# A change to a kernel

A Trainium2 kernel in raw Bass for eight cores. Each change is traced through the code before it is run; then its result is given, and at the end why.

## The inputs

From the reference program:

~~~python
kernel_name = 'mk_seq_preln_d1_jaxref_2048_32a997'
def setup_inputs(seed: int = 0):
    np.random.seed(seed)
    _w = jnp.asarray
    def _L0_attn_setup():
        import jax, jax.numpy as jnp
        import numpy as np
        D_MODEL = 2048
        D_INNER = 4096
        LN_EPS = 1e-05
        key = jax.random.key(seed)
        k1, k2, k3, k4 = jax.random.split(key, 4)
        B, S = (2, 4096)
        x = jax.random.normal(k1, (B, S, D_MODEL), dtype=jnp.float32)
        gamma = jnp.ones((D_MODEL,), dtype=jnp.float32)
        beta = jnp.zeros((D_MODEL,), dtype=jnp.float32)
        W_in = jax.random.normal(k2, (2 * D_INNER, D_MODEL), dtype=jnp.float32) * 0.02
        W_out = jax.random.normal(k3, (D_MODEL, D_INNER), dtype=jnp.float32) * 0.02
        dt_min, dt_max = (0.001, 0.1)
        dt = jax.random.uniform(k4, (D_INNER,), dtype=jnp.float32) * (dt_max - dt_min) + dt_min
        return {'x': x, 'gamma': gamma, 'beta': beta, 'W_in': W_in, 'W_out': W_out, 'dt': dt}
    _L0_attn_in = _L0_attn_setup()
    def _L0_ffn_setup():
        import jax, jax.numpy as jnp
        import numpy as np
        DIM = 2048
        HID = 5632
        ZERO_POINT = 128.0
        def _qlinear(x, wq, scale):
            W = (wq.astype(jnp.float32) - ZERO_POINT) * scale[:, None]
            return jnp.einsum('bsd,hd->bsh', x, W)
        key = jax.random.key(seed)
        ks = jax.random.split(key, 7)
        B, S = (4, 2048)
        sg = jax.random.uniform(ks[1], (HID,)) * (0.02 / np.sqrt(DIM)) + 0.0001
        su = jax.random.uniform(ks[3], (HID,)) * (0.02 / np.sqrt(DIM)) + 0.0001
        sd = jax.random.uniform(ks[5], (DIM,)) * (0.02 / np.sqrt(HID)) + 0.0001
        return {'x': jax.random.normal(ks[0], (B, S, DIM), dtype=jnp.float32), 'wq_gate': jax.random.randint(ks[2], (HID, DIM), 0, 256, dtype=jnp.int32), 's_gate': sg, 'wq_up': jax.random.randint(ks[4], (HID, DIM), 0, 256, dtype=jnp.int32), 's_up': su, 'wq_down': jax.random.randint(ks[6], (DIM, HID), 0, 256, dtype=jnp.int32), 's_down': sd}
    _L0_ffn_in = _L0_ffn_setup()
    _d = {
        "L0_attn_x": _L0_attn_in["x"],
        "L0_attn_gamma": _L0_attn_in["gamma"],
        "L0_attn_beta": _L0_attn_in["beta"],
        "L0_attn_W_in": _L0_attn_in["W_in"],
        "L0_attn_W_out": _L0_attn_in["W_out"],
        "L0_attn_dt": _L0_attn_in["dt"],
        "L0_ffn_wq_gate": _L0_ffn_in["wq_gate"],
        "L0_ffn_s_gate": _L0_ffn_in["s_gate"],
        "L0_ffn_wq_up": _L0_ffn_in["wq_up"],
        "L0_ffn_s_up": _L0_ffn_in["s_up"],
        "L0_ffn_wq_down": _L0_ffn_in["wq_down"],
        "L0_ffn_s_down": _L0_ffn_in["s_down"],
    }
    _x0 = _d["L0_attn_x"]
    _d["L0_attn_x"] = jax.random.normal(jax.random.fold_in(jax.random.key(seed), 1), (4, 8192, 2048), dtype=_x0.dtype)
    del _x0
    return _d
~~~

## The kernel

This version passes the check below. Parts that the changes do not touch are left out, as marked.

~~~python
import contextlib
import numpy as np
import concourse.bass as bass
import concourse.mybir as mybir
from concourse.bass_utils import run_bass_kernel_spmd
from concourse.alu_op_type import AluOpType as OP
F32 = mybir.dt.float32
BF16 = mybir.dt.bfloat16
F16 = mybir.dt.float16
I32 = mybir.dt.int32
AF = mybir.ActivationFunctionType
AX = mybir.AxisListType.X
NCORES = 8
TPC = 4096
NB = 4
T = 1024
HT = 512
D = 2048
ND = 16
NE = 16
NM = 8
NGU = 22
EPS = 1e-5
GROUPS = []
for _b in range(NB):
    for _p in range(2):
        GROUPS += [("in", _b, _p, _i) for _i in range(NE)]
        GROUPS += [("out", _b, _p, _i) for _i in range(NM)]
for _b in range(NB):
    for _p in range(2):
        GROUPS += [("gu", _b, _p, _i) for _i in range(NGU)]
        GROUPS += [("dn", _b, _p, _i) for _i in range(NM)]
NG = len(GROUPS)
KIND = [g[0] for g in GROUPS]
PH2 = [g[0] in ("gu", "dn") for g in GROUPS]
KC = [11 if g[0] == "dn" else 8 for g in GROUPS]
def ordinals(kinds):
    out, count = [], 0
    for k in KIND:
# ... lines 40 to 42 left out
IN_NO = ordinals(("in",))
GU_NO = ordinals(("gu",))
R_NO = ordinals(("out", "dn"))
STAGE_NO = ordinals(())
_s = -1
for _n, _g in enumerate(GROUPS):
    if _g[3] == 0 and _g[0] in ("in", "gu"):
        _s += 1
    STAGE_NO[_n] = _s
RING = 21504
def ring_place(n):
    kind, b, pt, i = GROUPS[n]
# ... lines 55 to 59 left out
    if kind == "gu":
# ... lines 61 to 64 left out
LO = [ring_place(n)[0] for n in range(NG)]
PLACE = [ring_place(n)[1] for n in range(NG)]
HI = [LO[n] + 7 * KC[n] * 128 for n in range(NG)]
FLIP = [GROUPS[n][0] == "gu" and GROUPS[n][2] == 1 for n in range(NG)]
# ... lines 69 to 71 left out
    over = [m for m in range(max(0, n - 6), n) if LO[m] < hi and lo < HI[m]]
    return over[-1] if over else -1
FREE = [freed_by(n, slab_at(n, 0), slab_at(n, 0) + 4 * KC[n] * 128) for n in range(NG)]
FREE_S = [freed_by(n, slab_at(n, 4), slab_at(n, 4) + 3 * KC[n] * 128) for n in range(NG)]
W_COUNT = []
_c = [0] * 8
for _n in range(NG):
    _c[PLACE[_n]] += 1
    W_COUNT.append(16 * _c[PLACE[_n]])
LATE = [FREE[n] >= 0 and FREE[n] == n - 2 for n in range(NG)]
R_BUF, R_USE, R_PRIOR = [], [], []
_users = [[], [], []]
for _n in range(NG):
    _k = GROUPS[_n][3] % (3 if KIND[_n] == "out" else 2)
    R_BUF.append(_k)
    R_USE.append(len(_users[_k]))
    R_PRIOR.append(_users[_k][-1] if _users[_k] else -1)
    if KIND[_n] in ("out", "dn"):
        _users[_k].append(_n)
def pass_at(n):
    kind, b, pt, i = GROUPS[n]
    if kind == "out" and i == 0:
        kind, i = "in", NE
    if kind == "in":
        if b < NB - 1:
            return ("x", b + 1, i) if pt == 1 else None
        return ("f" if pt == 1 else "m", 0, i)
# ... lines 99 to 104 stand in the diff
    xt_in = nc.dram_tensor("xt", [NB, ND, 128, T], F32, kind="ExternalInput")
    winq = nc.dram_tensor("winq", [32, 128, 4096], F32, kind="ExternalInput")
    woutq = nc.dram_tensor("woutq", [2, NM, 128, 4096], F32, kind="ExternalInput")
    wguq = nc.dram_tensor("wguq", [44, 128, 4096], I32, kind="ExternalInput")
    wdnq = nc.dram_tensor("wdnq", [2, NM, 128, 5632], I32, kind="ExternalInput")
    cst_in = nc.dram_tensor("cst", [128, 136], F32, kind="ExternalInput")
    idm_in = nc.dram_tensor("idm", [128, 128], F32, kind="ExternalInput")
    dtr_in = nc.dram_tensor("dtr", [4096], F32, kind="ExternalInput")
    out_hbm = nc.dram_tensor("out", [NB, ND, 128, T], F32, kind="ExternalOutput")
    xs = nc.dram_tensor("xs", [NB, ND, 128, T], F32, kind="Internal")
    xa_s = nc.dram_tensor("xa_s", [NB, 4, 128, 4096], BF16, kind="Internal")
    xf_s = nc.dram_tensor("xf_s", [NB, 4, 128, 4096], F16, kind="Internal")
    wout_s = nc.dram_tensor("wout_s", [2, NM, 128, 4096], BF16, kind="Internal")
    wdn_s = nc.dram_tensor("wdn_s", [2, NM, 128, 5632], F16, kind="Internal")
    row1_s = nc.dram_tensor("row1_s", [NB, 5, T], F32, kind="Internal")
    row2_s = nc.dram_tensor("row2_s", [NB, 2, T], F32, kind="Internal")
    with contextlib.ExitStack() as st:
        def sb(name, shape, dt):
            return st.enter_context(nc.sbuf_tensor(name, shape, dt))
        X = sb("X", [128, 7 * 8 * HT], BF16)
        H = sb("H", [128, 7 * 11 * HT], BF16)
        ring = sb("ring", [128, RING], BF16)
        e12 = sb("e12", [128, 2048], F32)
        e3 = sb("e3", [128, HT], F32)
        rr = sb("rr", [128, 4096], F32)
        ch0 = sb("ch0", [128, T], F32)
# ... lines 131 to 141 left out
        bank_a = [st.enter_context(nc.psum_tensor(f"pa{i}", [128, HT], F32)) for i in range(3)]
        bank_b = [st.enter_context(nc.psum_tensor(f"pb{i}", [128, HT], F32)) for i in range(2)]
        bank_c = [st.enter_context(nc.psum_tensor(f"pc{i}", [128, HT], F32)) for i in range(2)]
        bank_s = st.enter_context(nc.psum_tensor("ps", [128, HT], F32))
        sems = []
        def sem(name):
            s = st.enter_context(nc.semaphore("s_" + name))
            sems.append(s)
            return s
        s_p = [None] + [sem(f"p{k}") for k in range(1, 8)]
        s_lnst = sem("lnst")
        s_e1, s_e2, s_e3 = sem("e1"), sem("e2"), sem("e3")
        s_g1, s_sz, s_sg, s_sil = sem("g1"), sem("sz"), sem("sg"), sem("sil")
        s_sqr, s_aff, s_rt1, s_rt2, s_dtexp, s_x0, s_rowe = (sem("sqr"), sem("aff"), sem("rt1"), sem("rt2"),
                                                             sem("dtexp"), sem("x0"), sem("rowe"))
        s_tr = sem("tr")
        s_c11, s_c12, s_c22, s_ss, s_sub = sem("c11"), sem("c12"), sem("c22"), sem("ss"), sem("sub128")
        s_t, s_h, s_ht, s_h1 = sem("t"), sem("h"), sem("ht"), sem("h1")
        s_re12, s_re3, s_r21 = sem("re12"), sem("re3"), sem("r21")
        s_xt, s_bn, s_step, s_v1, s_v2, s_cols, s_cols2 = (sem("xt"), sem("bn"), sem("step"), sem("v1"), sem("v2"),
                                                           sem("cols"), sem("cols2"))
        s_dtmin, s_dtw, s_py = sem("dtmin"), sem("dtw"), sem("py")
        s_d, s_xm, s_sx, s_sq2, s_xn2, s_pre = sem("d"), sem("xm"), sem("sx"), sem("sq2"), sem("xn2"), sem("pre")
        s_zc, s_gc, s_rmu = sem("zc"), sem("gc"), sem("rmu")
        s_w = [sem(f"w{i}") for i in range(8)]
        s_wb = [None, None, None, sem("wb3"), sem("wb4")]
# ... lines 168 to 177 stand in the diff
        s_pch = [sem(f"pch{i}") for i in range(4)]
        gam, bet, sdc = cst[:, 0:16], cst[:, 16:32], cst[:, 32:48]
        sgc, suc = cst[:, 48:92], cst[:, 92:136]
        def hf(lo, hi):
            return H[:, 2 * lo:2 * hi].bitcast(F32)
        z, sz = hf(14336, 15360), hf(15360, 16384)
        g, sg = hf(16384, 17408), hf(17408, 18432)
        z1, z2 = hf(14336, 14848), hf(14848, 15360)
        sz1, sz2 = hf(15360, 15872), hf(15872, 16384)
        g1, g2 = hf(16384, 16896), hf(16896, 17408)
        ch1 = hf(18688, 19712)
        r1p = hf(16384, 17408)
# ... lines 190 to 201 stand in the diff
            if b == 0:
                return rr[:, 3072 + (k % 2) * HT:3072 + (k % 2 + 1) * HT].bitcast(F16)
            return H[:, 31744 + (k % 2) * 1024:31744 + (k % 2 + 1) * 1024].bitcast(F16)
        def sum_bufs(b):
            return (ch1, ch0[:, :]) if b == 0 else (hf(15872, 16896), ch1)
        def pass_no(kind, b):
            if kind == "x":
                return b - 1
            return 3 + 2 * b + (kind == "f")
        def store_no(kind, b):
            return b - 1 if kind == "x" else 3 + b
# ... lines 213 to 220 left out
        def x_part(ph2, pos, lo, hi):
            v = X[:, pos * 4096 + lo * HT: pos * 4096 + hi * HT]
            return v.bitcast(F16) if ph2 else v
        def h_part(kc, pos, lo, hi):
            return H[:, (pos * kc + lo) * HT:(pos * kc + hi) * HT]
        def h_pair(kc, q, c):
            both = H[:, 2 * q * kc * HT:(2 * q + 2) * kc * HT]
            return both.rearrange("p (h c t) -> p h c t", h=2, c=kc)[:, :, c, :]
        def x_pair(c):
            both = X[:, 2 * (c // 8) * 4096:(2 * (c // 8) + 2) * 4096]
            return both.rearrange("p (h c t) -> p h c t", h=2, c=8)[:, :, c % 8, :]
        def halves(v):
            return v.rearrange("p (h t) -> p h t", h=2)
        def r_of(n):
            return R_BUF[n]
        def wait_fetched(E, n):
# ... lines 237 to 244 stand in the diff
            q = k // 8
            v = t[b, 2 * q:2 * q + 2].rearrange("h p (c t) -> c p h t", c=8)
            return v[k % 8]
        def load_room(E, n):
            if FREE[n] >= 0:
                E.wait_ge(s_p[3], FREE[n] + 1)
                E.wait_ge(s_p[4], FREE[n] + 1)
        def bank_a_room(E, m):
            if KIND[m] == "in":
                E.wait_ge(s_g1, IN_NO[m] + 1)
            elif KIND[m] == "gu":
                E.wait_ge(s_h1, GU_NO[m] + 1)
            else:
                E.wait_ge(s_r21, R_NO[m] + 1)
# ... lines 259 to 267 left out
        def d_count(kind, b):
            return ND * pass_no(kind, b)
        def h_total(n):
            kc, s = KC[n], STAGE_NO[n]
# ... lines 272 to 278 left out
        def tensor_program(E):
            def chain(n, p, bank, k, pos, start, early=None, last=None):
                kc, kind = KC[n], KIND[n]
                lo, hi = (0, kc) if early is None else ((0, kc - 1) if early else (kc - 1, kc))
                for c in range(lo, hi):
                    if last is not None and c == kc - 1:
                        E.wait_ge(*last)
                    if kind == "in" or kind == "gu":
                        mv = x_part(kind == "gu", pos, c, c + 1)
# ... lines 288 to 295 left out
            def consumer(n):
                return KIND[n] in ("out", "dn")
            def fresh_x(n):
                kind, b, pt, i = GROUPS[n]
                return i == 0 and pt == 0 and kind in ("in", "gu")
            def p1(n):
# ... lines 302 to 310 left out
                elif fresh_x(n):
                    E.wait_ge(s_xq[0], 16 * xround(n))
                if i == 0 and consumer(n):
                    s = STAGE_NO[n]
                    E.wait_ge(s_h, h_raw(s) + (8 if kind == "out" else 22))
                chain(n, 1, bank_a[n % 3], 0, 0, True)
            def p2(n, early=None):
# ... lines 318 to 324 left out
                elif fresh_x(n):
                    E.wait_ge(s_xq[2], 16 * xround(n))
                if GROUPS[n][3] == 0 and consumer(n):
                    E.wait_ge(s_h, h_raw(STAGE_NO[n] + 1) - (1 if KIND[n] == "out" else 2))
                    last = (s_h, h_raw(STAGE_NO[n] + 1))
# ... lines 330 to 367 left out
            def token_sums(b):
                E.wait_ge(s_sq2, ND * b + ND)
                for j in range(16):
                    src = sum_bufs(b)[j // 8]
                    mm = E.matmul(bank_s[:, j:j + 1], src[:, (j % 8) * 128:(j % 8 + 1) * 128], ones[:, :],
                                  start=True, stop=True)
                mm.then_inc(s_lnst, 1)
# ... lines 375 to 385 left out
            for n in range(NG):
# ... lines 387 to 392 left out
                if kind == "gu" and pt == 0 and b < NB - 1:
# ... lines 394 to 411 left out
                elif i == 1 and kind == "out":
# ... lines 413 to 417 left out
                elif i == 0 and n == 0:
# ... lines 419 to 426 left out
                elif kind in ("out", "dn"):
# ... lines 428 to 442 left out
                    if n + 1 < NG:
# ... lines 444 to 454 left out
        _k = 0
        for _m in range(NG):
            if KIND[_m] == "gu":
                _k += 1
                SUB_A[_m] = SUB_B[_m] = _k
            elif KIND[_m] == "dn":
                _k += 2
                SUB_A[_m], SUB_B[_m] = _k - 1, _k
        def vector_program(E):
# ... lines 464 to 469 left out
            def prep_first(n):
                if KIND[n] == "gu":
                    E.wait_ge(s_w[PLACE[n]], W_COUNT[n])
                    E.tensor_single_scalar(slabs(n, 0, 4), slabs(n, 0, 4), -128.0, OP.add).then_inc(s_sub, 1)
                elif KIND[n] == "dn":
                    E.wait_ge(s_w[PLACE[n]], W_COUNT[n])
                    E.tensor_single_scalar(slab(n, 0), slab(n, 0), -128.0, OP.add).then_inc(s_sub, 1)
            def prep_rest(n):
                if KIND[n] == "dn":
# ... lines 479 to 506 left out
            def first_stats(b, part):
# ... lines 508 to 510 left out
                elif part == 1:
# ... lines 512 to 514 left out
                elif part == 2:
# ... lines 516 to 523 left out
                elif part == 3:
# ... lines 525 to 536 left out
            def second_stats(b, part):
                m2, c3 = mvb[:, 0:8], nt[:, 16:24]
                if part == 0:
                    E.wait_ge(s_lnst, b + 1)
# ... lines 541 to 550 left out
                elif part == 1:
# ... lines 552 to 558 left out
            def piece(v, hh):
                settle()
                for j in range(2):
                    step(E.bn_stats(bnb[:, 6 * (2 * hh + j):6 * (2 * hh + j + 1)], v[:, j * HT:(j + 1) * HT]))
# ... lines 563 to 565 left out
            def x_sum(r, j):
# ... lines 567 to 574 left out
                elif j == 1:
# ... lines 576 to 579 left out
                elif j == 2:
# ... lines 581 to 586 left out
            def h_sums(n, s, i):
                kc = 8 if KIND[n] == "in" else 11
# ... lines 589 to 591 left out
                if KIND[n] == "in":
# ... lines 593 to 599 left out
                if c == 7 and KIND[n] == "gu" and GROUPS[n][1] < NB - 1:
                    nb = GROUPS[n][1] + 1
                    if GROUPS[n][2] == 0:
                        E.wait_ge(s_lnst, nb + 1)
                    else:
                        E.wait_ge(s_xst[0], 16 * (8 * store_no("f", nb) + 8))
                        E.wait_ge(s_xst[1], 16 * (8 * store_no("f", nb) + 8))
                E.tensor_tensor(hp(5, c), hp(3, c), hp(4, c), OP.subtract).then_inc(s_ht, 1)
                E.tensor_tensor(hp(1, c), hp(3, c), hp(1, c), OP.subtract).then_inc(s_ht, 1)
                E.wait_ge(s_ht, base + kc + 3 * c + 1)
                E.tensor_tensor(hp(6, c), hp(2, c), hp(5, c), OP.subtract).then_inc(s_ht, 1)
            def last_quarter(n):
                lo, b_c = e12_of(n) + HT, bank_c[n % 2]
                E.wait_ge(s_p[3], n + 1)
                E.wait_ge(s_e2, n + 1)
# ... lines 615 to 620 stand in the diff
                    E.wait_ge(s_re12, R_NO[n] + 1)
                    if KIND[n] == "out":
                        E.tensor_tensor(v, b_c[:, :], v, OP.add).then_inc(s_c12, 1)
                    else:
                        m = GROUPS[n][3]
                        E.scalar_tensor_tensor(v, b_c[:, :], sdc[:, m:m + 1], v, OP.mult, OP.add).then_inc(s_c12, 1)
            def gate_in(n):
                kind, b, pt, i = GROUPS[n]
                k = IN_NO[n]
                E.wait_ge(s_sg, k + 1)
                E.tensor_tensor(sg, g, sg, OP.mult).then_inc(s_t, 1)
                E.wait_ge(s_sz, k + 1)
                E.tensor_tensor(sz, z, sz, OP.mult).then_inc(s_t, 1)
                E.wait_ge(s_t, 2 * k + 2)
                e = pt * NE + i
                E.scalar_tensor_tensor(h_pair(8, i // 8, i % 8), halves(sz), dtw[:, e:e + 1], halves(sg),
                                       OP.mult, OP.mult).then_inc(s_h, 1)
                h_sums(n, STAGE_NO[n], i)
            def gate_gu(n):
# ... lines 640 to 642 left out
                E.wait_ge(s_sil, GU_NO[n] + 1)
                E.wait_ge(s_p[4], n + 1)
                E.scalar_tensor_tensor(h_part(11, 2 * q, c, c + 1), bank_a[n % 3][:, :], suc[:, t:t + 1], gu_s1,
                                       OP.mult, OP.mult).then_inc(s_h1, 1)
                E.wait_ge(s_h1, GU_NO[n] + 1)
                E.sem_inc(s_h, 1)
                E.scalar_tensor_tensor(h_part(11, 2 * q + 1, c, c + 1), e3[:, :], suc[:, t:t + 1], gu_s2,
                                       OP.mult, OP.mult).then_inc(s_h, 1)
                h_sums(n, STAGE_NO[n], i)
            def first_quarter(n):
                lo, b_b = e12_of(n), bank_b[n % 2]
                E.wait_ge(s_p[2], n + 1)
# ... lines 655 to 661 stand in the diff
                                    OP.add).then_inc(s_c11, 1)
                    return
                kind, b, pt, m = GROUPS[n]
                v = R[r_of(n)][:, 0:HT]
                wait_fetched(E, n)
                if kind == "dn" and pt == 0:
                    E.wait_ge(s_rmu, NM * b + m + 1)
                if kind == "out":
                    E.tensor_tensor(v, b_b[:, :], v, OP.add).then_inc(s_c11, 1)
                else:
                    E.scalar_tensor_tensor(v, b_b[:, :], sdc[:, m:m + 1], v, OP.mult, OP.add).then_inc(s_c11, 1)
            def second_row(n):
                b_c = bank_c[n % 2]
                E.wait_ge(s_p[5], n + 1)
                if KIND[n] in ("in", "gu"):
                    E.wait_ge(s_e3, n + 1)
                    E.tensor_tensor(g2 if KIND[n] == "in" else e3[:, :], b_c[:, :], e3[:, :],
# ... lines 679 to 681 left out
                v = R[r_of(n)][:, 1536:2048]
# ... lines 683 to 686 left out
            def add_e12(n):
                lo = e12_of(n)
                v = R[r_of(n)][:, 0:1024]
                E.wait_ge(s_e2, n + 1)
                E.wait_ge(s_c11, n + 1)
                E.tensor_tensor(v, v, e12[:, lo:lo + 1024], OP.add).then_inc(s_re12, 1)
            def add_e3(n):
                v = R[r_of(n)][:, 1536:2048]
# ... lines 695 to 697 left out
            def add_c21(n):
                kind, b, pt, m = GROUPS[n]
                v = R[r_of(n)][:, 1024:1536]
# ... lines 701 to 706 left out
            def run_pass(n):
                kind, b, k = pass_at(n)
                if kind == "m":
                    SX, SQ = sum_bufs(b)
                    if k >= 1:
                        v = pass_buf("m", b, k - 1)
                        E.wait_ge(s_sqr, ND * b + k)
                        if k == 1:
                            E.tensor_copy(SQ, v).then_inc(s_sq2, 1)
                        else:
                            E.wait_ge(s_sq2, ND * b + k - 1)
                            E.tensor_tensor(SQ, SQ, v, OP.add).then_inc(s_sq2, 1)
                    if k == ND:
                        return
# ... lines 721 to 727 stand in the diff
                        E.tensor_copy(SX, v).then_inc(s_sx, 1)
                    else:
                        E.wait_ge(s_sx, ND * b + k)
                        E.tensor_tensor(SX, SX, v, OP.add).then_inc(s_sx, 1)
                    return
                if k == ND:
                    return
# ... lines 735 to 741 stand in the diff
                    E.tensor_tensor(v, v, tab[1], OP.mult).then_inc(s_xm, 1)
                    return
                if b == 0 and k < 2:
                    wait_kept(E, n - k - 1)
                E.wait_ge(s_xst[k % 2], 16 * (8 * store_no("f", b) + k // 2))
                E.tensor_tensor(stage_buf("f", b, k), v, tab[1], OP.mult).then_inc(s_xn2, 1)
            def prescale(n):
                kind, b, pt, i = GROUPS[n]
                if i == 0:
                    E.wait_ge(s_r1p, 16 * (b + 1))
                wait_fetched(E, n)
                v = R[r_of(n)]
                E.tensor_tensor(v[:, 0:1024], v[:, 0:1024], r1p, OP.mult)
                E.tensor_tensor(v[:, 1024:2048], v[:, 1024:2048], r1p, OP.mult).then_inc(s_pre, 1)
                E.wait_ge(s_pre, NM * b + i + 1)
            def unshift(n):
# ... lines 758 to 761 left out
                v = R[r_of(n)]
                E.tensor_tensor(v[:, 0:1024], v[:, 0:1024], ch0[:, :], OP.subtract)
                E.tensor_tensor(v[:, 1024:2048], v[:, 1024:2048], ch0[:, :], OP.subtract).then_inc(s_rmu, 1)
            def tile_stats(tt):
                E.wait_ge(s_ptile[tt % 3], 16 * (tt // 3 + 1))
                tile = X[:, 16384 + (tt % 3) * 4096:16384 + (tt % 3 + 1) * 4096].bitcast(F32)
                piece(tile[:, 0:1024], 0)
                piece(tile[:, 1024:2048], 1)
# ... lines 770 to 775 left out
            E.tensor_reduce(dtw[:, 32:33], rr[:, :], AX, OP.min).then_inc(s_dtmin, 1)
# ... lines 777 to 779 left out
            step(E.tensor_reduce(dtw[:, 33:34], rr[:, :], AX, OP.add))
# ... lines 781 to 791 left out
            for k in range(ND):
                v = hf(k * 1024, (k + 1) * 1024)
                E.wait_ge(s_pch[k // 4], 64)
                E.tensor_tensor(v, v, tab[0], OP.subtract).then_inc(s_py, 1)
                E.wait_ge(s_py, 2 * k + 1)
                E.tensor_tensor(v, v, tab[1], OP.mult).then_inc(s_py, 1)
# ... lines 798 to 803 left out
            for n in range(NG):
                kind, b, pt, i = GROUPS[n]
                m = n - 1
                late = n + 1 < NG and LATE[n + 1]
                if m >= 0:
                    last_quarter(m)
                if n + 1 < NG and not late:
                    prep_first(n + 1)
                    prep_rest(n + 1)
                if m >= 0 and KIND[m] == "in":
                    gate_in(m)
                if m >= 0 and KIND[m] == "gu":
# ... lines 816 to 820 left out
                if kind == "dn" and pt == 0:
                    unshift(n)
                if kind in ("out", "dn") and i == 0:
                    if kind == "dn" or pt == 1:
                        wait_fetched(E, n)
                    if kind == "dn" and pt == 0:
                        E.wait_ge(s_rmu, NM * b + 1)
                    second_row(n)
                first_quarter(n)
                if kind in ("in", "gu"):
# ... lines 831 to 837 left out
                elif kind == "out":
                    if i > 0:
                        second_row(n)
                    add_e12(n)
                    add_e3(n)
                    add_c21(n)
                else:
                    add_e12(n)
                    if i > 0:
                        second_row(n)
                    add_e3(n)
                    if late:
                        prep_first(n + 1)
# ... lines 851 to 858 stand in the diff
                    E.sem_inc(s_bn, 1)
                if kind == "out" and pt == 0 and b + 1 < NB and i < 5:
                    first_stats(b + 1, i)
                if kind == "out" and pt == 0 and b + 1 == NB and 2 <= i < 5:
                    second_stats(0, i - 2)
                if kind == "gu" and pt == 0 and b + 1 < NB and 17 <= i < 20:
                    second_stats(b + 1, i - 17)
                if pt == 1 and i in X_SUM_AT and (kind == "out" or (kind == "dn" and b + 1 < NB)):
                    for j in X_SUM_AT[i]:
                        x_sum(b + 1 if kind == "out" else b + 5, j)
            last_quarter(NG - 1)
        def scalar_program(E):
            def lift_e1(n):
                lo = e12_of(n)
                E.wait_ge(s_p[1], n + 1)
                if n >= 2:
                    if KIND[n - 2] in ("in", "gu"):
                        E.wait_ge(s_c12, n - 1)
                    else:
                        E.wait_ge(s_re12, R_NO[n - 2] + 1)
                lift(n, e12[:, lo:lo + HT], GROUPS[n][3], s_e1)
            def lift_e2(n):
                lo = e12_of(n) + HT
                E.wait_ge(s_p[6], n + 1)
                lift(n, e12[:, lo:lo + HT], GROUPS[n][3], s_e2)
            def lift_e3(n):
                E.wait_ge(s_p[7], n + 1)
                if n >= 1:
                    if KIND[n - 1] == "in":
                        E.wait_ge(s_c22, n)
                    elif KIND[n - 1] == "gu":
                        E.wait_ge(s_h, h_raw(STAGE_NO[n - 1]) + 2 * GROUPS[n - 1][3] + 2)
                    else:
                        E.wait_ge(s_re3, R_NO[n - 1] + 1)
                lift(n, e3[:, :], GROUPS[n][3] + 8, s_e3)
            def lift(n, dst, col, done):
                if KIND[n] == "dn":
                    E.activation(dst, bank_a[n % 3][:, :], AF.Identity, scale=sdc[:, col:col + 1]).then_inc(done, 1)
                else:
                    E.activation(dst, bank_a[n % 3][:, :], AF.Identity).then_inc(done, 1)
# ... lines 899 to 908 left out
            E.activation(rr[:, :], rr[:, :], AF.Exp, scale=-1.0, bias=dtw[:, 32:33]).then_inc(s_dtexp, 1)
# ... lines 910 to 915 left out
            for k in range(ND):
# ... lines 917 to 920 left out
            def affine(n, b, k):
                E.wait_ge(s_xm, ND * (b - 1) + k + 1)
# ... lines 923 to 927 left out
                E.activation(stage_buf("x", b, k), pass_buf("x", b, k), AF.Identity, scale=gam[:, k:k + 1],
                             bias=bet[:, k:k + 1]).then_inc(s_aff, 1)
            def square(b, k):
                v = pass_buf("m", b, k)
                E.wait_ge(s_sx, ND * b + k + 1)
                E.activation(v, v, AF.Square).then_inc(s_sqr, 1)
            for n in range(NG):
                kind, b, pt, i = GROUPS[n]
                m = n - 1
                if m >= 0 and KIND[m] == "in":
                    k = IN_NO[m]
# ... lines 939 to 944 left out
                if m >= 0 and KIND[m] == "gu":
                    t = GROUPS[m][2] * NGU + GROUPS[m][3]
                    E.wait_ge(s_c12, m + 1)
                    if GROUPS[m][3] >= 1:
                        E.wait_ge(s_h, h_raw(STAGE_NO[m]) + 2 * GROUPS[m][3])
# ... lines 950 to 952 left out
                if step is not None and step[2] >= 1:
                    if step[0] == "x":
                        affine(n, step[1], step[2] - 1)
                    elif step[0] == "m":
                        square(step[1], step[2] - 1)
                lift_e3(n)
                if n + 1 < NG:
                    lift_e1(n + 1)
                if kind == "in":
                    E.wait_ge(s_p[4], n + 1)
                    if IN_NO[n] >= 1:
                        E.wait_ge(s_h, IN_NO[n])
# ... lines 965 to 978 left out
                    if i == 5:
                        rows_out(True, 0)
                if kind == "gu" and pt == 0 and b + 1 < NB:
                    if i == 17:
                        E.wait_ge(s_v2, b + 2)
                        E.activation(nt[:, 24:32], nt[:, 16:24], AF.Sqrt).then_inc(s_rt2, 1)
                    if i == 20:
                        rows_out(True, b + 1)
        def gpsimd_program(E):
            def load(n):
                kind, b, pt, i = GROUPS[n]
# ... lines 990 to 1012 stand in the diff
                    E.wait_ge(s_g1, k + 1)
                    E.tensor_scalar(g, g, 15.0, -15.0, OP.min, OP.max).then_inc(s_gc, 1)
                    E.wait_ge(s_c12, m + 1)
                    E.tensor_scalar(sz2, z2, 15.0, -15.0, OP.min, OP.max).then_inc(s_zc, 1)
                if kind == "in":
                    E.wait_ge(s_c11, n + 1)
                    if IN_NO[n] >= 1:
                        E.wait_ge(s_h, IN_NO[n])
                    E.tensor_scalar(sz1, z1, 15.0, -15.0, OP.min, OP.max).then_inc(s_zc, 1)
        def sync_program(E):
            def keep(n):
                kind, b, pt, i = GROUPS[n]
                E.wait_ge(s_c12, n + 1)
# ... lines 1026 to 1032 stand in the diff
                    wait_kept(E, R_PRIOR[n])
                src = xt_in if kind == "out" and pt == 0 else xs
                E.dma_start(R[r_of(n)].rearrange("p (h t) -> p h t", h=2), xs_pair(src, b, i)).then_inc(s_rl[r_of(n)], 16)
            def load(n):
# ... lines 1037 to 1051 stand in the diff
                dst = (row2_s if second else row1_s)[b].rearrange("k (t p) -> (k t) p", p=128)
                E.dma_start(dst, rowst[0:16 if second else 40, :]).then_inc(s_row, 16)
            def table(kind, b):
                E.wait_ge(s_row, 16 * (row_no(kind == "f", b) + 1))
                if kind == "x":
                    E.dma_start(tab[0], row1_s[b, 0].partition_broadcast(128)).then_inc(s_tab, 16)
                    E.dma_start(tab[1], row1_s[b, 1].partition_broadcast(128)).then_inc(s_tab, 16)
                elif kind == "m":
                    E.dma_start(tab[0], row1_s[b, 3].partition_broadcast(128)).then_inc(s_tab, 16)
                else:
                    E.dma_start(tab[0], row2_s[b, 0].partition_broadcast(128)).then_inc(s_tab, 16)
                    E.dma_start(tab[1], row2_s[b, 1].partition_broadcast(128)).then_inc(s_tab, 16)
            def tile(tt):
                if tt >= 3:
                    E.wait_ge(s_bn, 2 * (tt - 2))
                dst = X[:, 16384 + (tt % 3) * 4096:16384 + (tt % 3 + 1) * 4096].bitcast(F32)
                E.dma_start(dst, x_in[tt * 128:(tt + 1) * 128, :]).then_inc(s_ptile[tt % 3], 16)
            for tt in range(3):
                tile(tt)
            E.dma_start(rr[:, :], dtr_in[:].partition_broadcast(128)).then_inc(s_dtin, 16)
            E.dma_start(dtw[:, 0:32], dtr_in[:].rearrange("(j p) -> p j", p=128),
                        allow_slow_non_contiguous=True).then_inc(s_dtcol, 16)
            for tt in range(3, 8):
                tile(tt)
            E.dma_start(cst[:, :], cst_in[:, :]).then_inc(s_cst, 16)
            E.dma_start(idm[:, :], idm_in[:, :]).then_inc(s_cst, 16)
            for k in range(ND):
                E.dma_start(hf(k * 1024, (k + 1) * 1024), xt_in[0, k]).then_inc(s_pch[k // 4], 16)
            spread(False, 0)
            E.wait_ge(s_dtw, 1)
            table("x", 0)
            E.wait_ge(s_xt, 4)
# ... lines 1084 to 1094 stand in the diff
                        E.wait_ge(s_sq2, ND * b + k)
                        chunk(kind, b, k + 1)
                    return
                if kind == "x":
                    E.wait_ge(s_aff, ND * (b - 1) + k)
                    dst = xa_s
                else:
# ... lines 1102 to 1109 stand in the diff
                if (kind, b) == ("f", 0):
                    E.wait_ge(s_lnst, 1)
# ... lines 1112 to 1119 stand in the diff
                m = n - 1
                for q in range(n, min(n + 4, NG)):
                    if FREE[q] == n - 1 and KIND[q] in ("out", "dn"):
                        load(q)
# ... lines 1124 to 1135 stand in the diff
                            E.wait_ge(s_bn, 16 + NE * (b + 1))
                        else:
                            E.wait_ge(s_sx, ND)
                            E.wait_ge(s_sq2, ND - 1)
                        E.wait_ge(s_t, 2 * IN_NO[m] + 1)
                        E.dma_start(r1p, row1_s[b, 2].partition_broadcast(128)).then_inc(s_r1p, 16)
                    else:
                        E.wait_ge(s_xm if b + 1 < NB else s_xn2, ND * (b + 1) if b + 1 < NB else ND)
                    fetch(n)
                if pass_at(n) is not None:
                    run_pass(n)
                if kind == "out":
                    if i == 0:
                        if pt == 0 and b + 1 == NB:
                            E.wait_ge(s_sq2, ND)
# ... lines 1151 to 1155 left out
                        E.wait_ge(s_h, h_raw(STAGE_NO[n] + 1))
                    if i + 2 < NM:
                        fetch(n + 2)
                if kind == "dn" and i + 1 < NM:
                    if i == 0:
                        E.wait_ge(s_sil, GU_NO[n])
                        E.wait_ge(s_h, h_raw(STAGE_NO[n] + 1))
                    fetch(n + 1)
                if kind in ("out", "dn"):
                    if i in X_LOAD_AT and pt == 1 and (kind == "out" or b + 1 < NB):
                        r = b + 1 if kind == "out" else b + 5
                        q = X_LOAD_AT[i]
                        if q == 0:
                            E.wait_ge(s_p[3], n)
                            E.wait_ge(s_p[4], n)
                        u = 8 * (store_no("x", r) if r < NB else store_no("f", r - NB)) + (4 if q < 2 else 8)
                        E.wait_ge(s_xst[0], 16 * u)
                        E.wait_ge(s_xst[1], 16 * u)
                        if r < NB:
# ... lines 1175 to 1182 stand in the diff
                        else:
                            spread(True, 0)
                if kind == "gu":
                    if i == 19 and pt == 0:
                        if b > 0:
                            E.wait_ge(s_rmu, NM * b)
                        if b + 1 < NB:
                            E.wait_ge(s_sq2, ND * (b + 2))
                        E.dma_start(ch0[:, :], row1_s[b, 4].partition_broadcast(128)).then_inc(s_mr, 16)
                    if i == 20:
                        if pt == 0 and b + 1 < NB:
                            E.wait_ge(s_sq2, ND * (b + 2))
                        if pt == 1 and b + 1 < NB:
                            E.wait_ge(s_xn2, ND * (b + 2))
# ... lines 1197 to 1199 left out
            keep(NG - 1)
            wait_kept(E, NG - 2)
            wait_kept(E, NG - 1)
# ... lines 1203 to 1225 left out
def quads(r0, r1, kc):
    n = r0.shape[0]
    a = r0.reshape(n, 128, 2, kc, 128).transpose(0, 2, 4, 3, 1)
# ... lines 1229 to 1231 left out
def _host_prep(inputs):
# ... lines 1233 to 1245 left out
    wo = Wout.reshape(2, NM, 128, 2, 2048)
    woutq = np.stack([quads(np.ascontiguousarray(wo[0, :, :, p]), np.ascontiguousarray(wo[1, :, :, p]), 8)
                      for p in range(2)])
    wguq = quads(wq_g.reshape(44, 128, D), wq_u.reshape(44, 128, D), 8)
    wd = wq_d.reshape(2, NM, 128, 2, 2816)
    wdnq = np.stack([quads(np.ascontiguousarray(wd[0, :, :, p]), np.ascontiguousarray(wd[1, :, :, p]), 11)
                     for p in range(2)])
    def cols_of(v, k):
        return v.reshape(k, 128).T
    cst = np.ascontiguousarray(np.concatenate([cols_of(gamma, 16), cols_of(beta, 16), cols_of(s_d, 16),
                                               cols_of(s_g, 44), cols_of(s_u, 44)], axis=1))
    shared = dict(winq=winq, woutq=woutq, wguq=wguq, wdnq=wdnq, cst=cst, dtr=np.ascontiguousarray(dt),
                  idm=np.eye(128, dtype=np.float32))
    in_maps = []
    for c in range(NCORES):
# ... lines 1261 to 1263 left out
        m["xt"] = np.ascontiguousarray(xc.reshape(NB, T, ND, 128).transpose(0, 2, 3, 1))
# ... lines 1265 to 1272 left out
~~~

## The check

Each version is built for the chip and then run in the instruction-level simulator with its race detector on. The run must end, and the outputs must be finite and agree with the reference within bounds. A version can fail by a data race, a semaphore race, a deadlock, NaN or inf, wrong values, a read of memory that it has not written, or a refusal by the build. The simulator fills memory that was never written with NaN and refuses most reads of bytes that still belong to an earlier tile.

## Change 1, to the kernel above

~~~diff
--- before.py
+++ after.py
@@ -99,6 +99,20 @@
     if kind == "gu" and b < NB - 1 and i <= ND:
         return ("f" if pt == 1 else "m", b + 1, i)
     return None
+PASSES = [("x", 1), ("x", 2), ("x", 3)] + [(_k, _b) for _b in range(NB) for _k in ("m", "f")]
+def depth(kind, b):
+    return 2 if kind != "x" and b > 0 else 3
+def place_of(kind, b, k):
+    if (kind, b) == ("m", 0) and k == ND - 1:
+        return 1
+    return k % depth(kind, b)
+CH_COUNT = {}
+_c = [0] * 3
+for _kind, _b in PASSES:
+    for _k in range(ND):
+        _p = place_of(_kind, _b, _k)
+        _c[_p] += 1
+        CH_COUNT[_kind, _b, _k] = 16 * _c[_p]
 def build_program():
     nc = bass.Bass("TRN2", target_bir_lowering=False)
     x_in = nc.dram_tensor("x", [TPC, D], F32, kind="ExternalInput")
@@ -168,10 +182,11 @@
         s_dc = [sem(f"dc{i}") for i in range(4)]
         s_rl = [sem(f"rl{i}") for i in range(3)]
         s_rst = [sem(f"rst{i}") for i in range(3)]
-        s_ch = [sem(f"ch{i}") for i in range(2)]
+        s_ch = [sem(f"ch{i}") for i in range(3)]
         s_xst = [sem(f"xst{i}") for i in range(2)]
         s_xq = [sem(f"xq{i}") for i in range(4)]
-        s_nat = sem("nat")
+        s_nat = [sem(f"nat{i}") for i in range(2)]
+        s_rq, s_rsthalf = sem("rq"), sem("rsthalf")
         s_row, s_tab, s_r1p, s_mr = sem("row"), sem("tab"), sem("r1p"), sem("mr")
         s_cst, s_dtin, s_dtcol = sem("cst"), sem("dtin"), sem("dtcol")
         s_ptile = [sem(f"ptile{i}") for i in range(3)]
@@ -190,12 +205,13 @@
         R = [rr[:, 0:2048], rr[:, 2048:4096], hf(14336, 16384)]
         gu_g, gu_g1, gu_g2 = rr[:, 2048:3072], rr[:, 2048:2560], rr[:, 2560:3072]
         gu_s, gu_s1, gu_s2 = rr[:, 3072:4096], rr[:, 3072:3584], rr[:, 3584:4096]
-        nat = rr[:, 0:1024]
+        nat = [rr[:, 0:1024], rr[:, 1024:2048]]
         tab = [rr[:, 0:1024], rr[:, 1024:2048]]
         def pass_buf(kind, b, k):
+            j = place_of(kind, b, k)
             if kind == "m":
-                return [tab[1], rr[:, 2048:3072]][k % 2] if b == 0 else [ch0[:, :], tab[1]][k % 2]
-            return [ch0[:, :], ch1][k % 2]
+                return [tab[1], rr[:, 2048:3072], rr[:, 3072:4096]][j] if b == 0 else [ch0[:, :], tab[1]][j]
+            return [ch0[:, :], ch1, rr[:, 2048:3072]][j]
         def stage_buf(kind, b, k):
             if kind == "x":
                 return rr[:, 3072 + (k % 2) * HT:3072 + (k % 2 + 1) * HT].bitcast(BF16)
@@ -237,8 +253,12 @@
             E.wait_ge(s_rl[R_BUF[n]], 16 * (R_USE[n] + 1))
         def wait_kept(E, n):
             E.wait_ge(s_rst[R_BUF[n]], 16 * (R_USE[n] + 1))
+            if before_gu(n):
+                E.wait_ge(s_rsthalf, 16 * (STAGE_NO[n] - 6))
         def e12_of(n):
             return (n % 2) * 1024
+        def before_gu(n):
+            return n + 1 < NG and KIND[n] != "gu" and KIND[n + 1] == "gu"
         def xs_pair(t, b, m):
             return t[b].rearrange("(h m) p t -> m p h t", h=2)[m]
         def quad_pair(t, b, k):
@@ -615,6 +635,8 @@
                 if KIND[n] == "in":
                     E.tensor_tensor(z2, b_c[:, :], e12[:, lo:lo + HT], OP.add).then_inc(s_c12, 1)
                 elif KIND[n] == "gu":
+                    if GROUPS[n][3] == 0:
+                        wait_kept(E, n - 1)
                     E.tensor_tensor(gu_g2, b_c[:, :], e12[:, lo:lo + HT], OP.add).then_inc(s_c12, 1)
                 else:
                     v = R[r_of(n)][:, HT:1024]
@@ -655,7 +677,7 @@
                 if KIND[n] in ("in", "gu"):
                     E.wait_ge(s_e1, n + 1)
                     if KIND[n] == "gu" and GROUPS[n][3] == 0:
-                        wait_kept(E, n - 1)
+                        E.wait_ge(s_rq, 16 * (STAGE_NO[n] - 7))
                     if KIND[n] == "in" and GROUPS[n][3] == 0 and n > 0:
                         wait_kept(E, n - 3)
                     E.tensor_tensor(z1 if KIND[n] == "in" else gu_g1, b_b[:, :], e12[:, lo:lo + HT],
@@ -721,7 +743,7 @@
                     v = pass_buf("m", b, k)
                     if k == 0:
                         E.wait_ge(s_tab, tab_count("m", b))
-                    E.wait_ge(s_ch[k % 2], 16 * (8 * pass_no("m", b) + k // 2 + 1))
+                    E.wait_ge(s_ch[place_of("m", b, k)], CH_COUNT["m", b, k])
                     E.tensor_tensor(v, v, tab[0], OP.subtract).then_inc(s_d, 1)
                     E.wait_ge(s_d, d_count("m", b) + k + 1)
                     if k == 0:
@@ -735,7 +757,7 @@
                 v = pass_buf(kind, b, k)
                 if k == 0:
                     E.wait_ge(s_tab, tab_count(kind, b))
-                E.wait_ge(s_ch[k % 2], 16 * (8 * pass_no(kind, b) + k // 2 + 1))
+                E.wait_ge(s_ch[place_of(kind, b, k)], CH_COUNT[kind, b, k])
                 E.tensor_tensor(v, v, tab[0], OP.subtract).then_inc(s_d, 1)
                 E.wait_ge(s_d, d_count(kind, b) + k + 1)
                 if kind == "x":
@@ -851,8 +873,8 @@
                         prep_rest(n + 1)
                     add_c21(n)
                 if kind == "in" and pt == 0 and b + 1 < NB:
-                    E.wait_ge(s_nat, 16 * (NE * b + i + 1))
-                    piece(nat, i % 2)
+                    E.wait_ge(s_nat[i % 2], 16 * (NM * b + i // 2 + 1))
+                    piece(nat[i % 2], i % 2)
                     if i % 2 == 1:
                         gather(i // 2)
                     settle()
@@ -990,23 +1012,27 @@
                 load_room(E, n)
                 src = winq[pt * NE + i] if kind == "in" else wguq[pt * NGU + i]
                 E.dma_start(slabs(n, 0, 4), src).then_inc(s_w[PLACE[n]], 16)
-            def narrow(j):
-                if j >= 4:
-                    E.wait_ge(s_dc[j % 4], 16 * (j // 4))
+            def narrow(t):
+                j, q = t // 4, t % 4
+                if j >= 1:
+                    E.wait_ge(s_dc[q], 16 * j)
                 if j < 16:
-                    E.dma_start(wout_s[j // 8, j % 8], woutq[j // 8, j % 8]).then_inc(s_dc[j % 4], 16)
-                else:
-                    E.dma_start(wdn_s[j // 8 - 2, j % 8], wdnq[j // 8 - 2, j % 8]).then_inc(s_dc[j % 4], 16)
+                    E.dma_start(wout_s[j // 8, j % 8, :, q * 1024:(q + 1) * 1024],
+                                woutq[j // 8, j % 8, :, q * 1024:(q + 1) * 1024]).then_inc(s_dc[q], 16)
+                else:
+                    E.dma_start(wdn_s[j // 8 - 2, j % 8, :, q * 1408:(q + 1) * 1408],
+                                wdnq[j // 8 - 2, j % 8, :, q * 1408:(q + 1) * 1408]).then_inc(s_dc[q], 16)
             for n in range(NG):
                 kind, b, pt, i = GROUPS[n]
                 m = n - 1
                 for q in range(n, min(n + 4, NG)):
                     if FREE[q] == n - 1 and KIND[q] in ("in", "gu"):
                         load(q)
-                if kind == "in" and b == 0 and i % 2 == 0:
-                    narrow(8 * pt + i // 2)
-                if kind == "in" and b > 0 and IN_NO[n] % 6 == 4:
-                    narrow(16 + (IN_NO[n] - 34) // 6)
+                if kind == "in" and b == 0:
+                    narrow(2 * IN_NO[n])
+                    narrow(2 * IN_NO[n] + 1)
+                if kind == "in" and b > 0 and (IN_NO[n] - 32) % 3 != 1:
+                    narrow(64 + 2 * ((IN_NO[n] - 32) // 3) + ((IN_NO[n] - 32) % 3) // 2)
                 if m >= 0 and KIND[m] == "in":
                     k = IN_NO[m]
                     E.wait_ge(s_c22, m + 1)
@@ -1026,7 +1052,17 @@
                 E.wait_ge(s_r21, R_NO[n] + 1)
                 E.wait_ge(s_re3, R_NO[n] + 1)
                 dst = out_hbm if kind == "dn" and pt == 1 else xs
+                if before_gu(n):
+                    E.wait_ge(s_rq, 16 * (STAGE_NO[n] - 6))
+                    E.dma_start(xs_pair(dst, b, i)[:, 0, HT:T], R[r_of(n)][:, HT:T]).then_inc(s_rsthalf, 16)
+                    E.dma_start(xs_pair(dst, b, i)[:, 1, :], R[r_of(n)][:, T:2 * T]).then_inc(s_rst[r_of(n)], 16)
+                    return
                 E.dma_start(xs_pair(dst, b, i), R[r_of(n)].rearrange("p (h t) -> p h t", h=2)).then_inc(s_rst[r_of(n)], 16)
+            def keep_first(n):
+                kind, b, pt, i = GROUPS[n]
+                dst = out_hbm if kind == "dn" and pt == 1 else xs
+                E.wait_ge(s_re12, R_NO[n] + 1)
+                E.dma_start(xs_pair(dst, b, i)[:, 0, 0:HT], R[r_of(n)][:, 0:HT]).then_inc(s_rq, 16)
             def fetch(n):
                 kind, b, pt, i = GROUPS[n]
                 if R_PRIOR[n] >= 0:
@@ -1037,15 +1073,19 @@
                 kind, b, pt, i = GROUPS[n]
                 load_room(E, n)
                 j = (0 if kind == "out" else 16) + 8 * pt + i
-                E.wait_ge(s_dc[j % 4], 16 * (j // 4 + 1))
+                E.wait_ge(s_dc[0], 16 * (j + 1))
                 if kind == "out":
+                    for q in range(1, 4):
+                        E.wait_ge(s_dc[q], 16 * (j + 1))
                     E.dma_start(slabs(n, 0, 4), wout_s[pt, i]).then_inc(s_w[PLACE[n]], 16)
                 else:
                     E.dma_start(slab(n, 0), wdn_s[pt, i, :, 0:1408]).then_inc(s_w[PLACE[n]], 16)
+                    for q in range(1, 4):
+                        E.wait_ge(s_dc[q], 16 * (j + 1))
                     E.dma_start(slabs(n, 1, 3), wdn_s[pt, i, :, 1408:5632]).then_inc(s_wb[PLACE[n]], 16)
             def chunk(kind, b, k):
                 src = xt_in if kind == "x" else xs
-                E.dma_start(pass_buf(kind, b, k), src[b, k]).then_inc(s_ch[k % 2], 16)
+                E.dma_start(pass_buf(kind, b, k), src[b, k]).then_inc(s_ch[place_of(kind, b, k)], 16)
             def spread(second, b):
                 j = row_no(second, b)
                 E.wait_ge(s_rowe, j + 1)
@@ -1084,11 +1124,20 @@
             def run_pass(n):
                 kind, b, k = pass_at(n)
                 if k == 0:
-                    if (kind, b) == ("m", 0):
+                    if depth(kind, b) == 3:
                         wait_kept(E, n - 1)
-                        chunk(kind, b, 1)
+                        if kind == "m":
+                            chunk(kind, b, 1)
+                        chunk(kind, b, 2)
                     if kind == "f" and b > 0:
                         chunk(kind, b, 1)
+                    return
+                if (kind, b) == ("m", 0):
+                    E.wait_ge(s_sq2, k)
+                    if k < ND - 3:
+                        chunk(kind, b, k + 2)
+                    elif k == ND - 2:
+                        chunk(kind, b, ND - 1)
                     return
                 if kind == "m":
                     if 1 <= k < ND - 1:
@@ -1102,8 +1151,11 @@
                     E.wait_ge(s_xn2, ND * b + k)
                     dst = xf_s
                 E.dma_start(quad_pair(dst, b, k - 1), halves(stage_buf(kind, b, k - 1))).then_inc(s_xst[(k - 1) % 2], 16)
-                if k + 1 < ND:
-                    chunk(kind, b, k + 1)
+                if k + depth(kind, b) - 1 < ND:
+                    chunk(kind, b, k + depth(kind, b) - 1)
+            def natural(b, j):
+                r0 = b * T + (j // 2) * 128
+                E.dma_start(nat[j % 2], x_in[r0:r0 + 128, (j % 2) * 1024:(j % 2 + 1) * 1024]).then_inc(s_nat[j % 2], 16)
             def open_pass(n):
                 kind, b, k = pass_at(n)
                 wait_kept(E, n - 2)
@@ -1112,8 +1164,9 @@
                 if kind == "f" and b > 0:
                     E.wait_ge(s_rmu, NM * b)
                 table(kind, b)
-                chunk(kind, b, 0)
-                if kind == "x" or (kind == "f" and b == 0) or (kind == "m" and b > 0):
+                if (kind, b) != ("f", 0):
+                    chunk(kind, b, 0)
+                if kind == "x" or (kind == "m" and b > 0):
                     chunk(kind, b, 1)
             for n in range(NG):
                 kind, b, pt, i = GROUPS[n]
@@ -1124,12 +1177,12 @@
                 if m >= 0 and KIND[m] in ("out", "dn"):
                     keep(m)
                 if kind == "in" and pt == 0 and b + 1 < NB:
-                    if i == 0 and b > 0:
-                        wait_kept(E, n - 2)
-                    if i > 0:
+                    if n == 0:
+                        natural(1, 0)
+                        natural(1, 1)
+                    if 0 < i < NE - 1:
                         E.wait_ge(s_bn, 16 + NE * b + i)
-                    r0 = (b + 1) * T + (i // 2) * 128
-                    E.dma_start(nat, x_in[r0:r0 + 128, (i % 2) * 1024:(i % 2 + 1) * 1024]).then_inc(s_nat, 16)
+                        natural(b + 1, i + 1)
                 if kind == "out" and i == 0:
                     if pt == 0:
                         if b + 1 < NB:
@@ -1175,8 +1228,18 @@
                             E.dma_start(x_part(False, q, 0, 8), xa_s[r, q]).then_inc(s_xq[q], 16)
                         else:
                             E.dma_start(x_part(True, q, 0, 8), xf_s[r - NB, q]).then_inc(s_xq[q], 16)
+                    if before_gu(n):
+                        keep_first(n)
                     if i == NM - 1 and n + 1 < NG and pass_at(n + 1) is not None:
                         open_pass(n + 1)
+                    if kind == "out" and pt == 1 and i == NM - 1 and b + 2 < NB:
+                        wait_kept(E, n - 1)
+                        natural(b + 2, 0)
+                        natural(b + 2, 1)
+                    if kind == "out" and i == 4 and pt == 0 and b + 1 == NB:
+                        E.wait_ge(s_lnst, 1)
+                        chunk("f", 0, 0)
+                        chunk("f", 0, 1)
                     if kind == "out" and i == 6 and pt == 0:
                         if b + 1 < NB:
                             spread(False, b + 1)
~~~

### Trace

**Step 1. The hunks.**
- Top level: `depth`, `place_of`, `CH_COUNT` give each chunk a place and a cumulative count.
- Semaphores: `s_ch` 2→3, `s_nat` 1→2, new `s_rq`, `s_rsthalf`.
- Buffers: `nat` gains `rr[:, 1024:2048]`; `pass_buf` gains `rr[:, 3072:4096]` (m, b=0) and `rr[:, 2048:3072]` (x, f0).
- `wait_kept` adds `s_rsthalf` where `before_gu`.
- Vector: `wait_kept(n-1)` moves from `first_quarter` to `last_quarter` of gu i=0, replaced by an `s_rq` wait; chunk and nat waits change.
- GpSimd: `narrow` moves quarter rows.
- Sync: `keep` splits, `keep_first` is new, `load` waits on four `s_dc`, passes prefetch deeper, `natural` prefetches two pieces, and f0's chunks 0 and 1 move to out i=4.

**Step 2. Places and counts.** `PASSES` is x1, x2, x3, m0, f0, m1, f1 and so on. `GROUPS` runs in(pt0), out(pt0), in(pt1), out(pt1) per b, so x passes sit in pt 1 of b=0..2, m0 in b=3 pt 0, f0 in b=3 pt 1, then the gu passes. The order agrees. For m0 the places are 0,1,2,...,12→0, 13→1, 14→2, 15→1. Counts accumulate per place, so uneven use is carried.

**Step 3. m0's slots.** `open_pass` issues chunk 0 only; at k=0 `wait_kept(E, n - 1)` precedes chunks 1 and 2. That keeps out i=7, whose buffer is 7%3=1, R[1]=`rr[2048:4096]`, exactly the bytes of places 1 and 2. At k=1, `s_sq2>=1` (chunk 0 squared and summed) precedes chunk 3 into place 0. At k=12, chunk 14 goes to place 2 after chunk 11. At k=13 nothing; at k=14, `s_sq2>=14` covers chunk 13, and chunk 15 takes place 1. Vector reaches `s_sq2`=14 inside its own k=14 call, before it needs chunk 15, so no cycle forms. R[0] is fetched after `s_sx>=ND` and `s_sq2>=ND-1`: chunk 12, the last in `tab[1]`, is finished. Chunk 15 in R[1] is covered by `E.wait_ge(s_sq2, ND)`.

**Step 4. x and f0 with three places.** Chunks 0 and 1 use `ch0` and `ch1`. Chunk 2 goes into R[1]'s first half, after `wait_kept(n-1)`, again i=7. At k, `s_aff` (or `s_xn2`) at k frees chunk k-1, and chunk k+2 has place (k+2)%3=(k-1)%3. At k=13 chunk 15 is issued; at 14 and later none. Can the next fetch into R[1] overtake the scalar engine's read of chunk 14 in `rr[2048:3072]`? At k=16 on out i=0, sync's `run_pass` waits `s_aff` up to ND, and this call stands before the code of `if kind == "out":`. Fetch of i=1 comes after it, so place 2 is free. For f0, `s_xn2` serves alike. The stage stores' own waits are partly left out, but the new buffer does not need them.

**Step 5. f0's early chunks.** They are issued at out i=4, pt 0, b=3, after `s_lnst>=1`. `sum_bufs(0)` is `(ch1, ch0)`, read by `token_sums`, whose last matmul increments `s_lnst`. Vector's `second_stats(0, 0)` needs the same count at i=2, so the matmuls are not later than that. `ch1` is hf 18688..19712, above R[2] (14336..16384) and r1p (16384..17408). `ch0` is next used by f0 itself. The source xs[0] is read there already by m0.

**Step 6. b>0 passes.** Depth 2: m opens with chunks 0 and 1 and then issues k+1 at k; f opens with 0, issues 1 at k=0, then k+1. `k + depth - 1` gives k+1. Same slots, same frees.

**Step 7. nat.** At n=0 pieces 0 and 1 are issued. At i=1, `s_bn >= 16+16b+1` frees piece 0 and piece 2 takes parity 0; at i=14, piece 15 takes parity 1 after piece 13. Vector's count is 8b+i//2+1 per parity, eight per b. For b=1 and 2, pieces 0 and 1 are issued at out pt 1 i=7 after `wait_kept(n-1)`: i=6, buffer 0, R[0]. The R[0] fetch of out pt 0 waits `s_bn` for all sixteen pieces. At n=0 `nat[1]` replaces `tab[1]`, last read by the final `E.tensor_tensor(v, v, tab[1], OP.mult)`. The `s_xt>=4` wait precedes; its increments are left out. Old `nat` already replaced `tab[0]` there, and sums over X need chunk 15 converted, hence multiplied. The printed lines show no gap, though this one is not fully visible.

**Step 8. narrow.** b=0: IN_NO 0..31 yield t=0..63, rows j=0..15, four quarters. For b>0, d=0 gives 64, d=2 gives 65, d=3 gives 66, d=95 gives 127: each once. `s_dc[q] >= 16*j` lets one transfer per semaphore fly. The skill's DMA page says two transfers sharing a semaphore can fill one another's count; that is avoided. `load` for out waits all four at 16(j+1); dn takes quarter 0 (0:1408), then waits the others. out i=7 pt 0 has j=7, issued by IN_NO 15, before out needs it. The casts stay on GpSimd, which that page requires.

**Step 9. The split store.** `before_gu` holds for n of stages 7..14: out b=3 pt 1 i=7 and seven dn i=7. All use R[1], since 7%3 and 7%2 are both 1. Counts: STAGE-6 = 1..8; the following gu stage is one higher, so STAGE-7 agrees. `keep_first` waits `s_re12`. The quarter 0:HT takes first_quarter's write, then `add_e12`; `last_quarter` touches only HT:1024, and `second_row`, `add_e3` and `add_c21` touch 1024 upward. It is final. `keep` waits `s_rq` first, so `s_rst` and `s_rsthalf` together imply all three pieces.

**Step 10. The moved wait.** gu i=0 writes `gu_g1`=`rr[2048:2560]`, the stored quarter, after `s_rq`. `gu_g2`=`rr[2560:3072]` is written in `last_quarter`, now after `wait_kept(n-1)`. Could `gu_s` (3072:4096) be written sooner? The scalar engine's gu branch begins with `E.wait_ge(s_c12, m + 1)`, an increment behind that wait. Did the old wait also guard H, which m's SX overwrites in `run_pass`? Vector has already waited on p3, p4, p5, e2 and e3 of n-1 in `second_row`, `add_e3`, `add_c21` and `last_quarter(m)`, so PE has left the group. R[2]'s older store was not named by the old wait either, and the m pass's first write still follows sync's later transfers; no line ties it to the change.

**Step 11. Deadlock.** Sync stops in `keep_first(n)` until vector's `add_e12(n)`. That needs fetch(n), issued earlier; gu weights, on GpSimd; and X loads, placed just above `keep_first`. `open_pass(n+1)` follows, and is needed only in group n+1. Vector in gu i=1 waits on `keep(n-1)`, which sync issues at the top of gu i=0 after `s_c12`, incremented in vector's gu i=0. The PE's order is partly left out, but nothing it waits on comes after `keep_first`.

**Step 12. Reuse and DRAM order.** The next fetch into R[1] passes `wait_kept(R_PRIOR)`, now with `s_rsthalf`. A dn pt 1 fetch of the split rows comes after that wait on the same engine. The last group has n+1=NG, so it takes the plain store.

**Step 13. Weighing.** No fault was met. The riskiest new access is vector's write of `gu_g1` while the rest of R[1] is still being stored; `E.wait_ge(s_rq, 16 * (STAGE_NO[n] - 7))` closes it. What remains is the left-out waits (`s_xt`, R[2]). The forecast is a pass.

Verdict before the run: it passes the check (chance of passing: 80 in 100).

### Result

The version passed the check. It also gave the right result on a Trainium2 chip.

## Why change 1 passed

A near version failed with a data race:

~~~text
RaceCondition: Single-core race (core 0)
WRITE(wdn_s) without proper synchronization with prior op WRITE(wdn_s) that updates s_dc0 to 272, but this WRITE only waited on s_dc0 >= 256. Both are SDMA packets (numbered per (queue, engine) ring, over the whole run, in the order their producers registered them): prior is packets on SWDGE queue 0 (qPoolDynamic) engines 0,1,2,3,4,5,6,7,8,9,10,11,12,13,14,15 (#99 on engine 0); current is packets on SWDGE queue 0 (qPoolDynamic) engines 0,1,2,3,4,5,6,7,8,9,10,11,12,13,14,15 (#101 on engine 0): same ring (engine 0), but no packet from #99 up to (not including) #101 carries DMB or WB, and a bit o [cut]
[cut]
~~~

From that version to this one:

~~~diff
--- before.py
+++ after.py
@@ -1032,5 +1032,5 @@
                     narrow(2 * IN_NO[n])
                     narrow(2 * IN_NO[n] + 1)
-                if kind == "in" and b > 0 and IN_NO[n] % 3 != 1:
+                if kind == "in" and b > 0 and (IN_NO[n] - 32) % 3 != 1:
                     narrow(64 + 2 * ((IN_NO[n] - 32) // 3) + ((IN_NO[n] - 32) % 3) // 2)
                 if m >= 0 and KIND[m] == "in":
~~~

The version holds because each cast transfer in `narrow` waits for the previous transfer on its own semaphore, and each `t` is issued once. The easiest place to break this was the selection of in-groups for b>0.

With `(IN_NO[n] - 32) % 3 != 1`, d = IN_NO-32 runs 0..95. d%3 = 0 gives an even `t`, d%3 = 2 the next odd one, so 64 calls cover t=64..127 once. Then j=t//4 is 16..31, each quarter q has one transfer per j, and `E.wait_ge(s_dc[q], 16 * j)` admits it only after the previous one on that semaphore.

The near version tested `IN_NO[n] % 3 != 1`. As 32%3 = 2, it skips d=2, 5, ... and fires on d=0 and d=1, and both compute t=64. So j=16, q=0 is issued twice into the same quarter of `wdn_s`. Both wait for 256; the first raises `s_dc[0]` to 272. These are the message's numbers: a write that updates s_dc0 to 272, and one that waited only for 256.

The deciding rule is the DMA skill page's: a shared engine or queue does not order two DMAs, only the completion semaphore does. The message applies it: same ring, no barrier. In the near version the odd `t` from 65 on, so quarters 1 and 3 of `wdn_s`, are never issued; what `load` would then do is not run.

The trace in hindsight. Step 8 decided it: it ran the filter by hand, d=0, 2, 3 and 95 giving 64, 65, 66 and 127. A recount agrees: 95//3 = 31, so 64+62+1 = 127, and b=0 gives t=0..63. It also named the hazard of two transfers on one semaphore; the near version put two in flight on `s_dc[0]`, and what the message reports of them is their unordered writes to the same bytes. Step 7 (what `s_xt` counts at n=0) and the R[2] and H part of step 10 rested on left-out lines and an inference, and step 11 on a PE order only partly printed. The pass settles those three for the simulator's run; the chip run gave the right result as well.

To carry over. When a cast is split into quarter transfers scheduled by a residue of a running group number, list the index for the first few groups from the real starting number: each index must occur exactly once, and if one is issued again before its first transfer has been waited for, two DMAs pass the same semaphore wait and write the same bytes unordered.
